# A change to a kernel

A Trainium2 kernel in raw Bass for eight cores. Each change is traced through the code before it is run; then its result is given, and at the end why.

## The inputs

From the reference program:

~~~python
kernel_name = 'mk_seq_preln_d1_jaxref_1024_330d30'
def setup_inputs(seed: int = 0):
    np.random.seed(seed)
    _w = jnp.asarray
    def _L0_attn_setup():
        import jax, jax.numpy as jnp
        import numpy as np
        KEY_DIM = 64
        key = jax.random.key(seed)
        ks = jax.random.split(key, 5)
        B, N, D, H, K, V = (2, 2048, 1024, 16, 64, 64)
        scale = 0.02
        return {'x': jax.random.normal(ks[0], (B, N, D), dtype=jnp.float32), 'query_proj': jax.random.normal(ks[1], (H, K, D), dtype=jnp.float32) * scale, 'key_proj': jax.random.normal(ks[2], (D, K), dtype=jnp.float32) * scale, 'value_proj': jax.random.normal(ks[3], (D, V), dtype=jnp.float32) * scale, 'output_proj': jax.random.normal(ks[4], (D, H, V), dtype=jnp.float32) * scale}
    _L0_attn_in = _L0_attn_setup()
    def _L0_ffn_setup():
        import jax, jax.numpy as jnp
        import numpy as np
        D_MODEL = 1024
        M = 64
        INNER = 16
        key = jax.random.key(seed)
        ks = jax.random.split(key, 9)
        def init(k, shape, fan_in):
            bound = 1.0 / np.sqrt(fan_in)
            return jax.random.uniform(k, shape, jnp.float32, -bound, bound)
        x = jax.random.normal(ks[0], (16, 4096, D_MODEL), dtype=jnp.float32)
        Win = init(ks[1], (D_MODEL, M), D_MODEL)
        bin_ = init(ks[2], (M,), D_MODEL)
        W1 = init(ks[3], (M, INNER), 1)
        b1 = init(ks[4], (M, INNER), 1)
        W2 = init(ks[5], (M, INNER), INNER)
        b2 = init(ks[6], (M,), INNER)
        Wout = init(ks[7], (M, D_MODEL), M)
        bout = init(ks[8], (D_MODEL,), M)
        return {'x': x, 'Win': Win, 'bin_': bin_, 'W1': W1, 'b1': b1, 'W2': W2, 'b2': b2, 'Wout': Wout, 'bout': bout}
    _L0_ffn_in = _L0_ffn_setup()
    _d = {
        "L0_attn_x": _L0_attn_in["x"],
        "L0_attn_query_proj": _L0_attn_in["query_proj"],
        "L0_attn_key_proj": _L0_attn_in["key_proj"],
        "L0_attn_value_proj": _L0_attn_in["value_proj"],
        "L0_attn_output_proj": _L0_attn_in["output_proj"],
        "L0_ffn_Win": _L0_ffn_in["Win"],
        "L0_ffn_bin_": _L0_ffn_in["bin_"],
        "L0_ffn_W1": _L0_ffn_in["W1"],
        "L0_ffn_b1": _L0_ffn_in["b1"],
        "L0_ffn_W2": _L0_ffn_in["W2"],
        "L0_ffn_b2": _L0_ffn_in["b2"],
        "L0_ffn_Wout": _L0_ffn_in["Wout"],
        "L0_ffn_bout": _L0_ffn_in["bout"],
    }
    _x0 = _d["L0_attn_x"]
    _d["L0_attn_x"] = jax.random.normal(jax.random.fold_in(jax.random.key(seed), 1), (4, 4096, 1024), dtype=_x0.dtype)
    del _x0
    return _d
~~~

## The kernel

This version passes the check below. Parts that the changes do not touch are left out, as marked.

~~~python
import contextlib
import numpy as np
import ml_dtypes
import concourse.bass as bass
import concourse.mybir as mybir
from concourse.bass_utils import run_bass_kernel_spmd
from concourse.alu_op_type import AluOpType as ALU
F32 = mybir.dt.float32
BF16 = mybir.dt.bfloat16
AF = mybir.ActivationFunctionType
D = 1024
DCH = 8
NOWN = 2048
NFULL = 4096
NHP = 8
NK = 4
NTW = 512
NTILES = 32
NSLAB = 8
# ... lines 20 to 27 stand in the diff
for _k, _hp, _a, _b in SEGS:
    SEG_AT.append(SEG_AT[-1] + _b - _a)
NG = SEG_AT[-1]
SEG_OF = [s for s in range(len(SEGS)) for _ in range(SEG_AT[s + 1] - SEG_AT[s])]
LAST = NK - 1
GROUPS = [[4 * b + t for t in range(4)] for b in range(LAST)] + [[12, 13], [14, 15]]
GROUP_OF = {t: gi for gi, ts in enumerate(GROUPS) for t in ts}
def last_part(s):
    return SEGS[s][3] == 32
def queries_of(s):
# ... lines 38 to 79 stand in the diff
USES = phase_a_order() + later_order()
# ... lines 81 to 86 stand in the diff
    then_inc = matmul = transpose = tensor_copy = tensor_scalar = tensor_tensor = wait_ge
    scalar_tensor_tensor = bn_stats = bn_aggr = wait_ge
SLOT = 92
SCORES = 22
# ... lines 91 to 103 stand in the diff
    head = {"pe": next(pe), "dve": next(dve)}
    counts = {w: {} for w in ("pe_s", "pe_v", "pe", "dve_s", "dve_v", "dve")}
    def run(which, gen, where):
        counts[where][now[0]] = counts[where].get(now[0], 0) + 1
# ... lines 108 to 119 stand in the diff
    for g in range(-2, NG + 1):
        now[0] = g
        forced = 0
        if g + 2 < NG:
            s = SEG_OF[g + 2]
# ... lines 125 to 135 stand in the diff
        s = SEG_OF[g]
        halves = pv_at(s, g - SEG_AT[s])
        forced += force([("sev", USE_NO["V", (SEGS[s][2] + h // 2) // 4, 0] + 1) for h in halves], "_v")
        pe_lag = min(pe_lag + PIECE * forced, PE_LAG)
# ... lines 140 to 147 stand in the diff
            t += switch + PIECE
            switch = 0
        pe_lag = max(0, pe_lag + t - SLOT)
        room = SLOT + (0 if g + 1 in SEG_AT else DVE_LAG)
        while head["dve"] is not None and ok(head["dve"][0], 1) and dve_lag + head["dve"][1] <= room:
            dve_lag += head["dve"][1]
            run("dve", dve, "dve")
        dve_lag = max(0, dve_lag - SLOT)
    return counts
def build_nc():
    nc = bass.Bass("TRN2", target_bir_lowering=False)
    x_own = nc.dram_tensor("x_own", [NOWN, D], F32, kind="ExternalInput").ap()
    x_oth = nc.dram_tensor("x_oth", [NOWN, D], F32, kind="ExternalInput").ap()
    wq_d = nc.dram_tensor("wq", [NHP, 128, DCH * 128], F32, kind="ExternalInput").ap()
    wk_d = nc.dram_tensor("wk", [128, DCH * 64], F32, kind="ExternalInput").ap()
    wv_d = nc.dram_tensor("wv", [128, DCH * 64], F32, kind="ExternalInput").ap()
    wp_d = nc.dram_tensor("wp", [128, DCH * D], F32, kind="ExternalInput").ap()
    win_d = nc.dram_tensor("win2", [128, DCH * 128], F32, kind="ExternalInput").ap()
    wout_d = nc.dram_tensor("wout2", [128, D], F32, kind="ExternalInput").ap()
# ... lines 167 to 171 left out
    bout_d = nc.dram_tensor("boutbc", [128, D], F32, kind="ExternalInput").ap()
    ident_d = nc.dram_tensor("ident", [128, 128], BF16, kind="ExternalInput").ap()
    out_d = nc.dram_tensor("out", [NOWN, D], F32, kind="ExternalOutput").ap()
    xo_r = x_own.rearrange("(t p) d -> t p d", p=128)
    xt_r = x_oth.rearrange("(t p) d -> t p d", p=128)
    out_r = out_d.rearrange("(t p) d -> t p d", p=128)
    def xtile(i):
        return xo_r[i] if i < OTILES else xt_r[i - OTILES]
    st = contextlib.ExitStack()
    with st:
        def sbuf(name, shape, dt):
            return st.enter_context(nc.sbuf_tensor(name, shape, dt))
        def psum(name, shape):
            return st.enter_context(nc.psum_tensor(name, shape, F32))
        def sem(name):
            return st.enter_context(nc.semaphore("sem_" + name))
        wqb = sbuf("wqb", [128, NHP, DCH, 128], BF16)
        xtra = sbuf("xtra", [128, 4, D], F32)
        wpb = xtra[:, :, :].rearrange("p t d -> p (t d)").bitcast(BF16).rearrange("p (c d) -> p c d", d=D)
        wkb = sbuf("wkb", [128, DCH, 128], BF16)
        wvb = sbuf("wvb", [128, DCH, 64], BF16)
        winb = sbuf("winb", [128, DCH, 128], BF16)
        woutb = sbuf("woutb", [128, D], BF16)
        identb = sbuf("identb", [128, 128], BF16)
        boutbc = sbuf("boutbc_s", [128, D], F32)
        ones1 = sbuf("ones1", [1, 128], F32)
        w1p = sbuf("w1p_s", [128, 8], F32)
        b1p = sbuf("b1p_s", [128, 8], F32)
        b1adj = sbuf("b1adj", [128, 8], F32)
        w2p = sbuf("w2p_s", [128, 8], F32)
        bin2 = sbuf("bin2_s", [128, 1], F32)
        b2h = sbuf("b2h_s", [128, 1], F32)
        mhalf = sbuf("mhalf", [128, 1], F32)
        lnst = sbuf("lnst", [128, 4, 12], F32)
        lnmv = sbuf("lnmv", [128, 4, 2], F32)
        lnve = sbuf("lnve", [128, 4, 1], F32)
        rstd = sbuf("rstd", [128, 4, 1], F32)
        k2t = sbuf("k2t", [128, NFULL], BF16)
        vab = sbuf("vab", [128, 32, 65], BF16)
        r1t = sbuf("r1t", [128, 5, DCH, NTW], BF16)
        qt = sbuf("qt", [128, 2, NHP, NTW], BF16)
# ... lines 213 to 219 stand in the diff
        g2b = sbuf("g2b", [128, NTW], BF16)
        s2sb = sbuf("s2sb", [128, NTW], F32)[:, :]
        hz = [sbuf(f"hz{q}", [128, NTW], F32)[:, :] for q in range(2)]
        hr = [sbuf(f"hr{q}", [128, NTW], F32)[:, :] for q in range(2)]
        gacc = [sbuf(f"gacc{q}", [128, NTW], F32)[:, :] for q in range(2)]
        zt = [hz[0][:, 0:256], hz[0][:, 256:512], hz[1][:, 0:256], hz[1][:, 256:512]]
        warm = sbuf("warm", [128, 1], F32)
        r2t = r1t[:, 4]
        sps = [psum("spa", [128, 1024]), psum("spb", [128, 1024])]
        obk = psum("ob", [128, 1024])
        side = [psum("sda", [128, NTW]), psum("sdb", [128, NTW])]
        osum = obk[:, :].rearrange("p (h x) -> p h x", h=2)[:, :, 0:260]
        idl = sem("ident_load")
        small = sem("small_loads")
        xl = [sem(f"xload{q}") for q in range(4)]
        xtl = [sem(f"xtra_load{q}") for q in range(4)]
        wkl, wvl, wpl, winl, woutl = (sem(n + "_load") for n in ("wk", "wv", "wp", "win", "wout"))
        wql = [sem(f"wq_load{c}") for c in range(NHP)]
        boutl = sem("bout_load")
        ost = [sem(f"ostore{q}") for q in range(4)]
        pset = sem("pool_set")
        wset = sem("warm_set")
        veps = sem("var_eps")
        rsd = sem("rstd_set")
        bad = sem("bout_added")
        b1s = sem("b1adj_set")
        bns = sem("bn_stats")
        agg = sem("ln_aggr")
        nrm = sem("normed")
        sev = sem("side_evac")
        oev = sem("o_evac")
        rcp = sem("z_recip")
        onr = sem("o_normed")
# ... lines 253 to 269 left out
        smd = sem("side_mm")
        wkd = sem("wk_doubled")
        ptr = sem("first_transposed")
        pta = sem("first_transposes_moved_act")
        ptv = sem("first_transposes_moved_dve")
        kmm = sem("first_k_mm")
        kev = sem("first_k_evac")
# ... lines 277 to 282 stand in the diff
            else:
                e.wait_ge(xl[li % 4], 16 * (li // 4 + (li < 4)))
        def xt(li):
            return xtra[:, li - 4, :] if 4 <= li < 8 else xbuf[:, li % 4, :]
        def wait_ev(e, n):
            if n >= 0:
                e.wait_ge(sev, n + 1)
        kbank = [sps[1][:, 512:640], obk[:, 0:128]]
        qbank = [obk[:, 512 + 128 * i:640 + 128 * i] for i in range(3)] + [sps[1][:, 0:128]]
        def pe_side(te, note):
# ... lines 293 to 312 stand in the diff
                        r = te.matmul(bank[:], wkb[:, j, :], r1t[:, slab_buf(a), j, :],
                                      start=(j == 0), stop=(j == DCH - 1))
                elif kind == "V":
                    yield [free]
                    if a == 0:
                        te.wait_ge(wvl, 16)
                    wait_ev(te, n - 2)
                    for sl in range(4):
                        if sl:
                            yield []
                        for j in range(DCH):
                            r = te.matmul(bank[:, sl * 64:(sl + 1) * 64],
                                          r1t[:, slab_buf(a), j, sl * 128:(sl + 1) * 128],
                                          wvb[:, j, :], start=(j == 0), stop=(j == DCH - 1))
                elif kind == "Q":
                    yield [free]
                    if a == 0:
                        te.wait_ge(wql[b], 16)
                    wait_ev(te, n - 2)
                    for j in range(DCH):
                        if j:
                            yield []
                        r = te.matmul(bank[:], wqb[:, b, j, :], r1t[:, a, j, :],
                                      start=(j == 0), stop=(j == DCH - 1))
                elif kind == "ot":
                    yield [free, ("onr", 8 * a + b + 1)]
                    wait_ev(te, n - 2)
                    te.wait_ge(onr, 8 * a + b + 1)
                    view = bank[:, :].bitcast(BF16)
                    for c in range(4):
                        r = te.transpose(view[:, c * 128:(c + 1) * 128], on[:, b % 2, c, :], identb[:])
# ... lines 344 to 355 stand in the diff
                        r = te.matmul(bank[:], ot[:, blk % 2, c, t * 128:(t + 1) * 128],
# ... lines 357 to 366 stand in the diff
                        w = 128 * len(GROUPS[a])
                        r = te.matmul(bank[:, 0:w], winb[:, j, :], r2t[:, j, 0:w],
                                      start=(j == 0), stop=(j == DCH - 1))
                else:
                    gi, t = GROUP_OF[a], a % 4
                    yield [free, ("g2c", gi + 1)]
                    if a == 0 and b == 0:
# ... lines 374 to 376 left out
                    r = te.matmul(bank[:], g2b[:, t * 128:(t + 1) * 128],
                                  woutb[:, b * 512:(b + 1) * 512], start=True, stop=True)
                r.then_inc(smd, 1)
                note("smd", n + 1)
        def pv_half(te, s, h):
            k, hp, a, b = SEGS[s]
            n = SEG_AT[s + 1] - SEG_AT[s]
            i, hd = h // 2, h % 2
            g = SEG_AT[s] + i
# ... lines 386 to 392 left out
        def ln_stats_a(v, li):
            q = li % 4
            wait_x(v, li)
            v.bn_stats(lnst[:, q, 0:6], xt(li)[:, 0:512])
        def ln_stats_b(v, li):
            q = li % 4
            v.bn_stats(lnst[:, q, 6:12], xt(li)[:, 512:1024]).then_inc(bns, 1)
            v.wait_ge(bns, li + 1)
            v.bn_aggr(lnmv[:, q, :], lnst[:, q, :]).then_inc(agg, 1)
        def ln_stats(v, li):
            ln_stats_a(v, li)
            ln_stats_b(v, li)
# ... lines 405 to 442 stand in the diff
                                  bank[:, 0:256].rearrange("p (m d) -> p m d", d=64)).then_inc(sev, 1)
# ... lines 444 to 467 stand in the diff
                else:
                    t = a % 4
                    xh = xbuf[:, t, b * 512:(b + 1) * 512]
                    v.tensor_tensor(xh, xh, bank[:], op=ALU.add).then_inc(sev, 1)
                    note("sev", n + 1)
                    yield [], 70
                    v.wait_ge(sev, n + 1)
                    if a == 0 and b == 0:
# ... lines 476 to 486 stand in the diff
                    v.wait_ge(sev, n + 1)
                    ln_stats_a(v, li)
# ... lines 489 to 500 stand in the diff
                    for p in range(8):
                        yield [], 60
                        z, hh = hz[p % 2][:, 0:w], hr[p % 2][:, 0:w]
                        ga, gb = gacc[p % 2][:, 0:w], gacc[(p + 1) % 2][:, 0:w]
                        v.tensor_scalar(z, s2sb[:, 0:w], w1p[:, p:p + 1], b1adj[:, p:p + 1],
                                        op0=ALU.mult, op1=ALU.add).then_inc(ffn, 1)
                        yield [], 60
# ... lines 508 to 510 left out
                        if p:
                            yield [], 75
                            v.wait_ge(ffn, f + 2 * p + 2)
                        if p == 1:
                            v.scalar_tensor_tensor(ga, hr[0][:, 0:w], b2h[:], hh, op0=ALU.add,
                                                   op1=ALU.add).then_inc(gac, 1)
                        elif 1 < p < 7:
                            v.wait_ge(gac, 6 * a + p - 1)
                            v.tensor_tensor(ga, gb, hh, op=ALU.add).then_inc(gac, 1)
                        elif p == 7:
                            v.wait_ge(gac, 6 * a + 6)
                            v.tensor_tensor(g2b[:, 0:w], gb, hh, op=ALU.add).then_inc(g2c, 1)
                    note("g2c", a + 1)
        counts = pace(pe_side, dve_side)
        def run(gen, n):
            for _ in range(n):
                next(gen, None)
        block = st.enter_context(nc.Block())
        @block.tensor
        def _(te):
            gen = pe_side(te, lambda *a: None)
            next(gen)
            te.wait_ge(idl, 16)
            for step in range(5):
                if step < 4:
                    te.wait_ge(nrm, step + 1)
                    if step >= 2:
                        te.wait_ge(pta, step - 1)
# ... lines 539 to 545 stand in the diff
                    continue
                if i < 3:
                    te.wait_ge(pta, i + 1)
                else:
                    te.wait_ge(ptv, 1)
                if i == 0:
                    te.wait_ge(wql[0], 16)
                for j in range(DCH):
                    r = te.matmul(qbank[i], wqb[:, 0, j, :], r1t[:, 0, j, i * 128:(i + 1) * 128],
                                  start=(j == 0), stop=(j == DCH - 1))
                if i >= 2:
                    r.then_inc(qmm, 1)
                if i == 0:
                    te.wait_ge(wkd, 1)
                if i >= 2:
                    te.wait_ge(kev, i - 1)
                for j in range(DCH):
# ... lines 563 to 572 stand in the diff
                    r = g + 2 - SEG_AT[s]
                    if r == 0 and s > 0:
                        wait_ev(te, max(USE_NO.get(q, -1) for q in queries_of(s)))
                    if s == 0:
                        te.wait_ge(kev, min(r + 2, 4))
                    elif k == 0 and hp == 0 and (a + r) % 4 == 0:
                        wait_ev(te, USE_NO["K", (a + r) // 4, 0])
# ... lines 580 to 582 left out
                    for hh in range(2):
                        rows = slice(64 * hh, 64 * hh + 64)
                        if k < LAST:
                            q = qt[rows, k % 2, hp, :]
                        else:
                            i, q0 = hp % 4, 256 * (hp // 4)
                            q = qt[rows, k % 2, 2 * i:2 * i + 2, q0:q0 + 256]
                        mm = te.matmul(sps[g % 2][:, hh * 512:(hh + 1) * 512],
                                       k2t[rows, mc * 128:(mc + 1) * 128], q, start=True, stop=True)
                    mm.then_inc(smm, 1)
                else:
                    te.wait_ge(ex, g + 1)
                run(gen, counts["pe_v"].get(g, 0))
                if g >= 0:
                    s = SEG_OF[g]
                    k, hp, a, b = SEGS[s]
                    for h in pv_at(s, g - SEG_AT[s]):
                        if h == 0 and s > 0:
                            before = SEGS[s - 1]
                            if before[0] == 0:
                                te.wait_ge(oev, s)
                            else:
                                te.wait_ge(onr, 8 * before[0] + before[1] + 1)
                        if k == 0 and hp == 0 and h % 8 == 0:
                            wait_ev(te, USE_NO["V", (a + h // 2) // 4, 0])
                        pv_half(te, s, h)
                run(gen, counts["pe"].get(g, 0))
            run(gen, 1 << 20)
            wait_ev(te, USE_NO["ot", LAST, NHP - 1])
            for t in GROUPS[-1]:
                for h in range(2):
                    for c in (NHP - 2, NHP - 1):
                        r = te.matmul(sps[t % 2][:, h * 512:(h + 1) * 512],
                                      ot[:, LAST % 2, c, t % 4 * 128:(t % 4 + 1) * 128],
                                      wpb[:, c, h * 512:(h + 1) * 512], start=(c == NHP - 2),
                                      stop=(c == NHP - 1))
                r.then_inc(opt, 1)
            for n, t in enumerate(GROUPS[-1]):
                te.wait_ge(xad, n + 1)
                for h in range(2):
                    te.matmul(sps[t % 2][:, h * 512:(h + 1) * 512], ones1[:],
                              boutbc[0:1, h * 512:(h + 1) * 512], start=True, stop=False)
# ... lines 625 to 631 stand in the diff
            te.wait_ge(rtv, 1)
            for j in range(DCH):
                r = te.matmul(obk[:, 0:256], winb[:, j, :], r2t[:, j, 256:512],
                              start=(j == 0), stop=(j == DCH - 1))
            r.then_inc(s2t, 1)
            te.wait_ge(g2c, len(GROUPS))
            for t in GROUPS[-1]:
# ... lines 639 to 642 left out
        def o_out(v, s):
            k, hp, a, b = SEGS[s]
            v.wait_ge(pvd, s + 1)
            if k == 0:
                if a == 0:
                    v.tensor_copy(oacc[:, hp], osum).then_inc(oev, 1)
                else:
                    v.tensor_tensor(oacc[:, hp], oacc[:, hp], osum, op=ALU.add).then_inc(oev, 1)
            if last_part(s):
                n = 8 * k + hp
                src = oacc[:, hp] if k == 0 else osum
# ... lines 654 to 659 stand in the diff
                                    src[:, :, :, 0:64], zrec[:, n % 2].to_broadcast([128, 2, 4, 64]),
                                    op=ALU.mult)
                r.then_inc(onr, 1)
        @block.vector
        def _(v):
            ln_stats(v, 0)
            ln_stats(v, 1)
            ln_norm(v, 0)
            ln_norm(v, 1)
# ... lines 669 to 675 stand in the diff
                          side[1][:, :].bitcast(BF16).rearrange("p (j t) -> p j t", t=128)).then_inc(ptv, 1)
            v.wait_ge(qmm, 1)
            v.tensor_copy(qt[:, 0, 0, 0:384], obk[:, 512:896]).then_inc(qev, 1)
            v.wait_ge(qmm, 2)
            v.tensor_copy(qt[:, 0, 0, 384:512], qbank[3]).then_inc(qev, 1)
            gen = dve_side(v, lambda *a: None)
            next(gen)
            for g in range(-2, NG + 1):
                run(gen, counts["dve_s"].get(g, 0))
                if g > 0 and g in SEG_AT:
                    o_out(v, SEG_AT.index(g) - 1)
                if g == SEG_AT[32]:
                    v.wait_ge(small, 16 * 5)
                    v.scalar_tensor_tensor(b1adj[:], w1p[:], bin2[:], b1p[:], op0=ALU.mult, op1=ALU.add)
                run(gen, counts["dve_v"].get(g, 0))
                run(gen, counts["dve"].get(g, 0))
            run(gen, 1 << 20)
            for n, t in enumerate(GROUPS[-1]):
                li = NTILES + t
                v.wait_ge(opt, n + 1)
                v.tensor_tensor(xbuf[:, t % 4, :], xbuf[:, t % 4, :], sps[t % 2][:], op=ALU.add).then_inc(xad, 1)
                v.wait_ge(xad, n + 1)
                ln_stats(v, li)
                ln_norm(v, li)
            v.wait_ge(rtt, 2)
            v.tensor_copy(r2t[:, :, 384:512], side[1][:, :].bitcast(BF16).rearrange("p (j t) -> p j t", t=128)
                          ).then_inc(rtv, 1)
            for p in range(8):
                v.wait_ge(rel, p + 1)
                dst = g2b[:, 256:512] if p == 7 else gacc[p % 2][:, 0:256]
                if p == 0:
                    v.tensor_scalar(dst, zt[p % 4], w2p[:, p:p + 1], b2h[:], op0=ALU.mult,
                                    op1=ALU.add).then_inc(gtl, 1)
                else:
                    v.wait_ge(gtl, p)
                    v.scalar_tensor_tensor(dst, zt[p % 4], w2p[:, p:p + 1], gacc[(p + 1) % 2][:, 0:256],
                                           op0=ALU.mult, op1=ALU.add).then_inc(g2c if p == 7 else gtl, 1)
            for t in GROUPS[-1]:
                for h in range(2):
                    v.wait_ge(fot, 2 * (t - GROUPS[-1][0]) + h + 1)
                    xh = xbuf[:, t % 4, h * 512:(h + 1) * 512]
                    v.tensor_tensor(xh, xh, sps[t % 2][:, h * 512:(h + 1) * 512], op=ALU.add).then_inc(oad, 1)
        @block.scalar
        def _(sc):
# ... lines 720 to 723 left out
            for step in range(5):
                if step < 3:
                    sc.wait_ge(ptr, step + 1)
                    sc.activation(r1t[:, 0, :, step * 128:(step + 1) * 128],
                                  side[step % 2][:, :].bitcast(BF16).rearrange("p (j t) -> p j t", t=128),
                                  AF.Copy).then_inc(pta, 1)
                i = step - 1
# ... lines 731 to 737 left out
            sc.activation(r2t[:, :, 256:384], side[0][:, :].bitcast(BF16).rearrange("p (j t) -> p j t", t=128),
# ... lines 739 to 745 left out
            for n, t in enumerate(GROUPS[-1]):
                sc.wait_ge(oad, 2 * n + 2)
                sc.dma_start(out_r[t][:, 512:1024], xbuf[:, t % 4, 512:1024]).then_inc(osa, 16)
            sc.wait_ge(osa, 32)
        def rstd_of(e, li):
            q = li % 4
            e.wait_ge(agg, li + 1)
            e.tensor_scalar(lnve[:, q, :], lnmv[:, q, 1:2], EPS, None, op0=ALU.add).then_inc(veps, 1)
            e.wait_ge(veps, li + 1)
            e.tensor_tensor(rstd[:, q, :], lnve[:, q, :], mhalf[:], op=ALU.pow).then_inc(rsd, 1)
        @block.gpsimd
        def _(e):
            e.dma_start(wkb[:, :, 0:64], wk_d.rearrange("p (j m) -> p j m", m=64)).then_inc(wkl, 16)
            e.dma_start(wqb[:, 0], wq_d[0].rearrange("p (j m) -> p j m", m=128)).then_inc(wql[0], 16)
            e.memset(warm[:], 0.0).then_inc(wset, 1)
            e.memset(mhalf[:], -0.5)
            e.memset(ones1[:], 1.0)
            e.memset(vab[:, :, 64:65], 1.0).then_inc(pset, 1)
            e.wait_ge(pset, 1)
            for i in range(NTILES):
# ... lines 766 to 774 stand in the diff
                    e.wait_ge(nrm, 8)
                    e.dma_start(wpb, wp_d.rearrange("p (c d) -> p c d", d=D)).then_inc(wpl, 16)
            for ts in GROUPS[:-1]:
                for t in ts:
                    rstd_of(e, NTILES + t)
# ... lines 780 to 815 stand in the diff
            e.wait_ge(osp, 32)
    return nc
_NC_CACHE = {}
def _get_nc():
    if "nc" not in _NC_CACHE:
        _NC_CACHE["nc"] = build_nc()
    return _NC_CACHE["nc"]
def host_prep(inputs):
# ... lines 824 to 837 left out
    def chunks(w):
        return np.ascontiguousarray(w.reshape(DCH, 128, -1).transpose(1, 0, 2).reshape(128, -1))
    wq = Wq.transpose(2, 0, 1).reshape(DCH, 128, NHP, 128)
    common = {
        "wq": np.ascontiguousarray(wq.transpose(2, 1, 0, 3).reshape(NHP, 128, D)),
        "wk": chunks(Wk),
        "wv": chunks(Wv),
        "wp": chunks(Wp.transpose(1, 2, 0).reshape(D, D)),
# ... lines 846 to 852 left out
        "boutbc": np.ascontiguousarray(np.broadcast_to(bout, (128, D))),
# ... lines 854 to 856 left out
    for c in range(8):
# ... lines 858 to 861 left out
        in_maps.append(m)
    return in_maps
def kernel(**inputs):
    in_maps = host_prep(inputs)
    nc = _get_nc()
    res = run_bass_kernel_spmd(nc, in_maps, core_ids=list(range(8)))
# ... lines 868 to 872 left out
~~~

## The check

Each version is built for the chip and then run in the instruction-level simulator with its race detector on. The run must end, and the outputs must be finite and agree with the reference within bounds. A version can fail by a data race, a semaphore race, a deadlock, NaN or inf, wrong values, a read of memory that it has not written, or a refusal by the build. The simulator fills memory that was never written with NaN and refuses most reads of bytes that still belong to an earlier tile.

## Change 1, to the kernel above

~~~diff
--- before.py
+++ after.py
@@ -20,8 +20,8 @@
 OTILES = 16
 EPS = 1e-5
 NPT = 8
-SEGS = [(0, 0, 0, 4), (0, 1, 0, 4), (0, 0, 4, 8), (0, 1, 4, 8)]
-SEGS += [(0, hp, 0, 8) for hp in range(2, NHP)]
+SEGS = [(0, hp, 4 * sl, 4 * sl + 4) for sl in range(2) for hp in range(4)]
+SEGS += [(0, hp, 0, 8) for hp in range(4, NHP)]
 SEGS += [(0, hp, 4 * sl, 4 * sl + 4) for sl in range(2, NSLAB) for hp in range(NHP)]
 SEGS += [(k, hp, 0, 32) for k in range(1, NK) for hp in range(NHP)]
 SEG_AT = [0]
@@ -38,42 +38,39 @@
     k, i, a, b = SEGS[s]
     return [("Q", k, c) for c in ([i] if k < LAST else [2 * (i % 4), 2 * (i % 4) + 1])]
 def pv_at(s, r):
-    if SEGS[s][0] > 0 and r < 4:
-        return [[], [], [0, 1, 2, 3], [4, 5, 6, 7]][r]
-    return list(range(2 * r - 2, 2 * r + 2)) if r % 2 else []
+    d = 1 if SEGS[s][0] == 0 else 2
+    if r < d:
+        return []
+    if r < 3 * d:
+        return list(range(3 * (r - d), 3 * (r - d) + 3))
+    return [2 * r, 2 * r + 1]
 def phase_a_order():
-    def slab(s):
-        return [("tr", i, 0) for i in range(4 * s, 4 * s + 4)] + [("K", s, 0)]
     def q(k, *chunks):
         return [("Q", k, c) for c in chunks]
-    o = [("V", 0, 0)] + q(0, 1) + slab(1) + [("V", 1, 0)]
-    o += q(0, 2, 3, 4, 5, 6, 7)
+    o = [("V", 0, 0)] + q(0, 1, 2, 3) + [("K", 1, 0), ("V", 1, 0)] + q(0, 4, 5, 6, 7)
     for s in range(2, NSLAB):
-        o += slab(s) + [("V", s, 0)]
-    return o + q(1, 0) + [("ot", 0, hp) for hp in range(NHP - 1)]
+        o += [("K", s, 0), ("V", s, 0)]
+    return o + q(1, 0)
 def output_parts(b):
     op = [[("op", 4 * b + t, h) for h in range(2)] for t in range(4)]
-    rt = [("rt", 4 * b + t, 0) for t in range(4)]
     fo = [("fo", 4 * b + t, h) for t in range(4) for h in range(2)]
-    return [op[0], op[1], rt[0:1] + op[2], rt[1:2] + op[3], rt[2:4], [("s2", b, 0)], fo[0:4], fo[4:8]]
+    return op + [[], [("s2", b, 0)], fo[0:4], fo[4:8]]
 def later_order():
     queries = [("Q", 1, c) for c in range(1, NHP)] + [("Q", k, c) for k in (2, 3) for c in range(NHP)]
     o = []
     for p in range(24):
         k, i = 1 + p // NHP, p % NHP
         if i == 0:
-            o += [("ot", k - 1, NHP - 1)]
             parts = output_parts(k - 1)
         for _ in range(1 + p % 2):
             o += [queries.pop(0)] if queries else []
-        o += [("ot", k, i - 1)] if i else []
         if k < LAST:
             o += parts[i]
         elif i < 4:
             o += parts[2 * i] + parts[2 * i + 1]
         else:
             o += [[("op", 12, 0), ("op", 12, 1), ("op", 13, 0), ("op", 13, 1)],
-                  [("rt", 12, 0), ("rt", 13, 0), ("s2", 3, 0)],
+                  [("s2", 3, 0)],
                   [("fo", t, h) for t in (12, 13) for h in range(2)],
                   [("oq", t, h) for t in (14, 15) for h in range(2)]][i - 4]
     return o + [("ot", LAST, NHP - 1)]
@@ -81,6 +78,18 @@
 USE_NO = {u: n for n, u in enumerate(USES)}
 def slab_buf(s):
     return s if s < 4 else 4 if s % 2 == 0 else 0
+def heads_moved(n):
+    k = 8 * LAST
+    return 16 * (n // 2 + 1) if n < k else 16 * (k // 2) + 32 * ((n - k) // 2 + 1)
+def transposes_after(p):
+    k, i = 1 + p // NHP, p % NHP
+    o = []
+    if k < LAST:
+        o += [("rt", 4 * (k - 1) + i - 1)] if 1 <= i <= 4 else []
+    else:
+        o += [("rt", 4 * (k - 1) + t) for t in {0: [0], 1: [1, 2], 2: [3]}.get(i, [])]
+        o += [("rt", t) for t in {4: [12], 5: [13]}.get(i, [])]
+    return o + ([("ot", k, i)] if p < 23 else [])
 class Dry:
     def wait_ge(self, *a, **k):
         return self
@@ -91,13 +100,14 @@
 SWITCH = 20
 HALF = 12
 PIECE = 22
-PE_LAG = 45
+PE_LAG = 25
 DVE_LAG = 40
+TR_LAG = 6
 def pace(pe_side, dve_side):
     at = {}
     now = [-2]
-    def note(name, value):
-        at[name, value] = now[0]
+    def note(name, value, later=0):
+        at[name, value] = now[0] + later
     def ok(need, lag):
         return all(v <= 0 or at.get((name, v), 1 << 30) <= now[0] - lag for name, v in need)
     pe, dve = pe_side(Dry(), note), dve_side(Dry(), note)
@@ -108,12 +118,12 @@
         head[which] = next(gen, None)
     def force(want, where):
         n = 0
-        while not ok(want, 0):
-            if head["pe"] is not None and ok(head["pe"], 0):
+        while not ok(want, -TR_LAG):
+            if head["pe"] is not None and ok(head["pe"], -TR_LAG):
                 run("pe", pe, "pe" + where)
                 n += 1
             else:
-                assert head["dve"] is not None and ok(head["dve"][0], 0), (now, head)
+                assert head["dve"] is not None and ok(head["dve"][0], -TR_LAG), (now, head)
                 run("dve", dve, "dve" + where)
         return n
     pe_lag = dve_lag = 0
@@ -125,11 +135,14 @@
             mc = SEGS[s][2] + g + 2 - SEG_AT[s]
             want = [("sev", USE_NO.get(q, -1) + 1) for q in queries_of(s)]
             want.append(("sev", USE_NO.get(("K", mc // 4, 0), -1) + 1))
+            if g == -2:
+                want.append(("sev", USE_NO["V", 0, 0] + 1))
             forced += force(want, "_s")
         ends = [s for s in range(len(SEGS)) if g == SEG_AT[s + 1]]
         for s in ends:
             if last_part(s):
                 note("onr", 8 * SEGS[s][0] + SEGS[s][1] + 1)
+                note("otd", 8 * SEGS[s][0] + SEGS[s][1] + 1, TR_LAG)
             dve_lag += 110 if last_part(s) else 75
         if g < 0 or g >= NG:
             continue
@@ -140,8 +153,6 @@
         t = SCORES + HALF * len(halves) + (SWITCH if halves or forced else 0)
         switch = 0 if halves or forced else SWITCH
         while head["pe"] is not None and ok(head["pe"], 1):
-            if not halves and SEGS[s][0] > 0 and g - SEG_AT[s] > 1:
-                break
             if pe_lag + t + switch + PIECE - SLOT > PE_LAG:
                 break
             run("pe", pe, "pe")
@@ -213,7 +224,7 @@
         ot = sbuf("ot", [128, 2, NHP, NTW], BF16)
         ptu = sbuf("ptu", [128, NPT, 1024], BF16)
         xbuf = sbuf("xbuf", [128, 4, D], F32)
-        r1u = sbuf("r1u", [128, 2, D], BF16)
+        r1u = sbuf("r1u", [128, 4, D], BF16)
         oacc = sbuf("oacc", [128, NHP, 2, 260], F32)
         zrec = sbuf("zrec", [128, 2, 2, 4, 1], F32)
         on = sbuf("on", [128, 2, 4, 128], BF16)
@@ -277,6 +288,8 @@
         qmm = sem("first_q_mm")
         qev = sem("first_q_evac")
         pvd = sem("pv_mm")
+        trl = [sem(f"tile_transposed{q}") for q in range(4)]
+        otl = [sem(f"heads_transposed{q}") for q in range(2)]
         def wait_x(e, li):
             if 4 <= li < 8:
                 e.wait_ge(xtl[li - 4], 16)
@@ -293,20 +306,11 @@
             for n, (kind, a, b) in enumerate(USES):
                 bank = side[n % 2]
                 free = ("sev", n - 1)
-                if kind in ("tr", "rt"):
-                    li = a if kind == "tr" else NTILES + a
-                    yield [free, ("nrm", li + 1)]
+                if kind == "K":
+                    yield [free, ("trd", 4 * a + 4)]
                     wait_ev(te, n - 2)
-                    te.wait_ge(nrm, li + 1)
-                    view = bank[:, :].bitcast(BF16)
-                    for j in range(DCH):
-                        if j == 4:
-                            yield []
-                        r = te.transpose(view[:, j * 128:(j + 1) * 128],
-                                         r1u[:, li % 2, j * 128:(j + 1) * 128], identb[:])
-                elif kind == "K":
-                    yield [("sev", n)]
-                    wait_ev(te, n - 1)
+                    for q in range(4):
+                        te.wait_ge(trl[q], 16 * a)
                     for j in range(DCH):
                         if j:
                             yield []
@@ -344,12 +348,13 @@
                 elif kind in ("op", "oq"):
                     blk, t = a // 4, a % 4
                     heads = NHP if kind == "op" else NHP - 2
-                    done = USE_NO["ot", blk, {0: NHP - 1, 12: 3, 14: 6}[a // 2 * 2 if blk == LAST else 0]]
-                    yield [free, ("sev", done + 1)]
+                    done = 8 * blk + ({12: 3, 14: 6}[a // 2 * 2] if blk == LAST else NHP - 1)
+                    yield [free, ("otd", done + 1)]
                     if a == 0 and b == 0:
                         te.wait_ge(wpl, 16)
                     wait_ev(te, n - 2)
-                    wait_ev(te, done)
+                    te.wait_ge(otl[done % 2], heads_moved(done))
+                    te.wait_ge(otl[1 - done % 2], heads_moved(done - 1))
                     for c in range(heads):
                         if c:
                             yield []
@@ -357,10 +362,13 @@
                                       wpb[:, c, b * 512:(b + 1) * 512],
                                       start=(c == 0), stop=(c == heads - 1))
                 elif kind == "s2":
-                    yield [("sev", n)]
+                    li = NTILES + GROUPS[a][-1]
+                    yield [free, ("trd", li + 1)]
                     if a == 0:
                         te.wait_ge(winl, 16)
-                    wait_ev(te, n - 1)
+                    wait_ev(te, n - 2)
+                    for t in GROUPS[a]:
+                        te.wait_ge(trl[t % 4], 16 * ((NTILES + t) // 4))
                     for j in range(DCH):
                         if j:
                             yield []
@@ -405,38 +413,34 @@
         def ln_norm(v, li):
             q = li % 4
             v.wait_ge(rsd, li + 1)
-            if 2 <= li < 6:
-                v.wait_ge(ptr, li - 1)
-            v.tensor_scalar(r1u[:, li % 2, :], xt(li), lnmv[:, q, 0:1], rstd[:, q, :],
+            if 4 <= li < 8:
+                v.wait_ge(ptr, li - 3)
+            elif li >= 8:
+                v.wait_ge(trl[q], 16 * (li // 4 - 1))
+            v.tensor_scalar(r1u[:, q, :], xt(li), lnmv[:, q, 0:1], rstd[:, q, :],
                             op0=ALU.subtract, op1=ALU.mult).then_inc(nrm, 1)
         def dve_side(v, note):
-            stats, norms = 5, 4
-            note("agg", stats)
+            stats = norms = 4
             late = []
             for n, (kind, a, b) in enumerate(USES):
-                if kind not in ("op", "rt", "s2", "fo"):
-                    ahead = [u[1] for u in USES[n:n + 4] if u[0] == "tr"]
-                    while ahead and stats <= ahead[-1]:
+                ahead = [4 * u[1] + 3 for u in USES[n:n + 6] if u[0] == "K" and n]
+                while ahead and norms <= ahead[0]:
+                    if stats <= min(norms + 1, NTILES - 1):
                         yield [], 70
                         ln_stats_a(v, stats)
                         yield [], 90
                         ln_stats_b(v, stats)
                         stats += 1
                         note("agg", stats)
-                    ahead = [u[1] for u in USES[n:n + 2] if u[0] == "tr"]
-                    while ahead and norms <= ahead[-1]:
+                    else:
                         yield [("agg", norms + 1)], 82
                         ln_norm(v, norms)
                         norms += 1
-                        note("nrm", norms)
+                        note("trd", norms, TR_LAG)
                 bank = side[n % 2]
                 yield [("smd", n + 1)], 42 if kind in ("V", "ot") else 70
                 v.wait_ge(smd, n + 1)
-                if kind == "tr":
-                    v.tensor_copy(r1t[:, slab_buf(a // 4), :, (a % 4) * 128:(a % 4 + 1) * 128],
-                                  bank[:, :].bitcast(BF16).rearrange("p (j t) -> p j t", t=128)
-                                  ).then_inc(sev, 1)
-                elif kind == "K":
+                if kind == "K":
                     v.tensor_copy(k2t[:, a * 512:(a + 1) * 512], bank[:]).then_inc(sev, 1)
                 elif kind == "V":
                     v.tensor_copy(vab[:, 4 * a:4 * a + 4, 0:64],
@@ -444,24 +448,16 @@
                 elif kind == "Q":
                     v.tensor_copy(qt[:, a % 2, b, :], bank[:]).then_inc(sev, 1)
                 elif kind == "ot":
-                    src = bank[:, :].bitcast(BF16)[:, 0:512]
-                    if a < LAST:
-                        v.tensor_copy(ot[:, a % 2, b, :], src).then_inc(sev, 1)
-                    else:
-                        i, q0 = b % 4, 256 * (b // 4)
-                        v.tensor_copy(ot[:, a % 2, 2 * i:2 * i + 2, q0:q0 + 256],
-                                      src.rearrange("p (c t) -> p c t", c=2)).then_inc(sev, 1)
+                    i, q0 = b % 4, 256 * (b // 4)
+                    v.tensor_copy(ot[:, a % 2, 2 * i:2 * i + 2, q0:q0 + 256],
+                                  bank[:, :].bitcast(BF16)[:, 0:512].rearrange("p (c t) -> p c t", c=2)
+                                  ).then_inc(sev, 1)
                 elif kind in ("op", "oq"):
                     t = a % 4
                     if b == 0:
                         wait_x(v, NTILES + a)
                     xh = xbuf[:, t, b * 512:(b + 1) * 512]
                     v.tensor_tensor(xh, xh, bank[:], op=ALU.add).then_inc(sev, 1)
-                elif kind == "rt":
-                    t = a % 4
-                    v.tensor_copy(r2t[:, :, t * 128:(t + 1) * 128],
-                                  bank[:, :].bitcast(BF16).rearrange("p (j t) -> p j t", t=128)
-                                  ).then_inc(sev, 1)
                 elif kind == "s2":
                     w = 128 * len(GROUPS[a])
                     v.tensor_copy(s2sb[:, 0:w], bank[:, 0:w]).then_inc(sev, 1)
@@ -476,11 +472,11 @@
                         v.wait_ge(boutl, 16)
                     v.tensor_tensor(xh, xh, boutbc[:, b * 512:(b + 1) * 512], op=ALU.add).then_inc(bad, 1)
                 note("sev", n + 1)
-                if late and kind != "rt":
+                if late:
                     li = late.pop()
                     yield [("agg", li + 1)], 82
                     ln_norm(v, li)
-                    note("nrm", li + 1)
+                    note("trd", li + 1, TR_LAG)
                 if kind == "op" and b == 1:
                     li = NTILES + a
                     yield [], 70
@@ -489,12 +485,12 @@
                     yield [], 90
                     ln_stats_b(v, li)
                     note("agg", li + 1)
-                    late.append(li)
-                if kind == "rt" and late:
-                    li = late.pop()
-                    yield [("agg", li + 1)], 82
-                    ln_norm(v, li)
-                    note("nrm", li + 1)
+                    if n + 1 < len(USES) and USES[n + 1][0] == "op":
+                        late.append(li)
+                    else:
+                        yield [("agg", li + 1)], 82
+                        ln_norm(v, li)
+                        note("trd", li + 1, TR_LAG)
                 if kind == "s2":
                     f = 16 * a
                     v.wait_ge(sev, n + 1)
@@ -539,7 +535,7 @@
                     view = side[step % 2][:, :].bitcast(BF16)
                     for j in range(DCH):
                         r = te.transpose(view[:, j * 128:(j + 1) * 128],
-                                         r1u[:, step % 2, j * 128:(j + 1) * 128], identb[:])
+                                         r1u[:, step, j * 128:(j + 1) * 128], identb[:])
                     r.then_inc(ptr, 1)
                 i = step - 1
                 if i < 0:
@@ -563,10 +559,11 @@
                     r = te.matmul(kbank[i % 2], wkb[:, j, :], r1t[:, 0, j, i * 128:(i + 1) * 128],
                                   start=(j == 0), stop=(j == DCH - 1))
                 r.then_inc(kmm, 1)
-            te.wait_ge(pset, 1)
-            te.wait_ge(qev, 2)
             for g in range(-2, NG):
                 run(gen, counts["pe_s"].get(g, 0))
+                if g == -2:
+                    te.wait_ge(pset, 1)
+                    te.wait_ge(qev, 2)
                 if g + 2 < NG:
                     s = SEG_OF[g + 2]
                     k, hp, a, b = SEGS[s]
@@ -625,7 +622,7 @@
                 te.wait_ge(nrm, NTILES + t + 1)
                 view = side[n][:, :].bitcast(BF16)
                 for j in range(DCH):
-                    r = te.transpose(view[:, j * 128:(j + 1) * 128], r1u[:, t % 2, j * 128:(j + 1) * 128],
+                    r = te.transpose(view[:, j * 128:(j + 1) * 128], r1u[:, t % 4, j * 128:(j + 1) * 128],
                                      identb[:])
                 r.then_inc(rtt, 1)
             te.wait_ge(rta, 1)
@@ -654,6 +651,8 @@
                 src = src.rearrange("p h (c e) -> p h c e", e=65)
                 if k == 0:
                     v.wait_ge(oev, s + 1)
+                if n >= 2:
+                    v.wait_ge(otl[n % 2], heads_moved(n - 2))
                 v.reciprocal(zrec[:, n % 2], src[:, :, :, 64:65]).then_inc(rcp, 1)
                 v.wait_ge(rcp, n + 1)
                 r = v.tensor_tensor(on[:, n % 2].rearrange("p c (h e) -> p h c e", h=2),
@@ -669,7 +668,6 @@
             ln_stats(v, 2)
             ln_norm(v, 2)
             ln_stats(v, 3)
-            ln_stats(v, 4)
             ln_norm(v, 3)
             v.wait_ge(ptr, 4)
             v.tensor_copy(r1t[:, 0, :, 384:512],
@@ -766,9 +764,8 @@
                 rstd_of(e, i)
                 if i == 2:
                     e.dma_start(wvb[:], wv_d.rearrange("p (j m) -> p j m", m=64)).then_inc(wvl, 16)
-                if 2 <= i <= NHP:
-                    e.dma_start(wqb[:, i - 1], wq_d[i - 1].rearrange("p (j m) -> p j m", m=128)
-                                ).then_inc(wql[i - 1], 16)
+                for c in {2: [1], 3: [2, 3], 5: [4], 6: [5], 7: [6], 8: [7]}.get(i, []):
+                    e.dma_start(wqb[:, c], wq_d[c].rearrange("p (j m) -> p j m", m=128)).then_inc(wql[c], 16)
                 if i == 20:
                     e.dma_start(winb[:], win_d.rearrange("p (j m) -> p j m", m=128)).then_inc(winl, 16)
                     e.dma_start(woutb[:], wout_d).then_inc(woutl, 16)
@@ -780,36 +777,71 @@
                 for t in ts:
                     e.wait_ge(bad, 2 * t + 2)
                     e.dma_start(out_r[t], xbuf[:, t % 4, :]).then_inc(ost[t % 4], 16)
+                for t in ts:
+                    if t + 4 < OTILES:
+                        e.wait_ge(ost[t % 4], 16 * (t // 4 + 1))
+                        e.dma_start(xbuf[:, t % 4, :], xo_r[t + 4]).then_inc(xl[t % 4], 16)
             for t in GROUPS[-1]:
                 rstd_of(e, NTILES + t)
             for q in range(4):
                 e.wait_ge(ost[q], 16 * (NK if q < 2 else NK - 1))
+        def tile_transpose(e, li, dst):
+            e.wait_ge(nrm, li + 1)
+            e.dma_start_transpose(dst, r1u[:, li % 4, :]).then_inc(trl[li % 4], 16)
+        def head_transpose(e, k, i):
+            n = 8 * k + i
+            if i == 0 and k >= 2:
+                wait_ev(e, USE_NO["op", 4 * (k - 2) + 3, 1])
+            e.wait_ge(onr, n + 1)
+            if k < LAST:
+                e.dma_start_transpose(ot[:, k % 2, i, :].rearrange("p (c t) -> p c t", c=4),
+                                      on[:, n % 2].rearrange("p c t -> p (c t)")).then_inc(otl[n % 2], 16)
+            else:
+                q0 = 256 * (i // 4)
+                for c in range(2):
+                    e.dma_start_transpose(
+                        ot[:, k % 2, 2 * (i % 4) + c, q0:q0 + 256].rearrange("p (c t) -> p c t", c=2),
+                        on[:, n % 2, 2 * c:2 * c + 2].rearrange("p c t -> p (c t)")).then_inc(otl[n % 2], 16)
         @block.sync
         def _(e):
             e.dma_start(identb[:], ident_d).then_inc(idl, 16)
             for i in range(4):
                 e.dma_start(xbuf[:, i, :], xtile(i)).then_inc(xl[i], 16)
             for i in range(4, 8):
-                wait_x(e, i - 3)
+                wait_x(e, i - 2)
                 e.dma_start(xt(i), xtile(i)).then_inc(xtl[i - 4], 16)
-            for i in range(8, NTILES):
-                e.wait_ge(nrm, i - 7 if i < 12 else i - 3)
+            for i in range(8, 12):
+                e.wait_ge(nrm, i - 7)
                 e.dma_start(xt(i), xtile(i)).then_inc(xl[i % 4], 16)
-                if i == 12:
+            for i in range(4, NTILES):
+                sl = i // 4
+                if sl in (5, 6, 7) and i % 4 == 0:
+                    wait_ev(e, max(n for n, u in enumerate(USES) if u[0] in "KVQ" and u[1] == (0 if u[0] == "Q" else sl - 2)
+                                   and (u[0] != "Q" or sl == 5)))
+                tile_transpose(e, i, r1t[:, slab_buf(sl), :, i % 4 * 128:i % 4 * 128 + 128])
+                if 8 <= i < NTILES - 4:
+                    e.dma_start(xt(i + 4), xtile(i + 4)).then_inc(xl[i % 4], 16)
+                elif i >= NTILES - 4:
+                    e.dma_start(xbuf[:, i % 4, :], xo_r[i % 4]).then_inc(xl[i % 4], 16)
+                if i == 10:
                     e.dma_start(w1p[:], w1p_d).then_inc(small, 16)
                     e.dma_start(b1p[:], b1p_d).then_inc(small, 16)
                     e.dma_start(w2p[:], w2p_d).then_inc(small, 16)
                     e.dma_start(bin2[:], bin2_d).then_inc(small, 16)
                     e.dma_start(b2h[:], b2h_d).then_inc(small, 16)
-                if i == 24:
+                if i == 20:
                     e.dma_start(boutbc[:], bout_d).then_inc(boutl, 16)
-            for t in range(4):
-                e.wait_ge(nrm, NTILES - 3 + t)
-                e.dma_start(xbuf[:, t, :], xo_r[t]).then_inc(xl[t], 16)
-            for k in range(1, NK):
-                for t in range(4):
-                    e.wait_ge(ost[t], 16 * k)
-                    e.dma_start(xbuf[:, t, :], xo_r[4 * k + t]).then_inc(xl[t], 16)
+            for hp in range(NHP):
+                head_transpose(e, 0, hp)
+            for p in range(24):
+                for u in transposes_after(p):
+                    if u[0] == "ot":
+                        head_transpose(e, u[1], u[2])
+                    else:
+                        t = u[1]
+                        if t == GROUPS[GROUP_OF[t]][0]:
+                            wait_ev(e, USE_NO["s2", GROUP_OF[t] - 1, 0] if t else USE_NO["V", 6, 0])
+                        tile_transpose(e, NTILES + t, r2t[:, :, t % 4 * 128:t % 4 * 128 + 128])
             for n, t in enumerate(GROUPS[-1]):
                 e.wait_ge(oad, 2 * n + 1)
                 e.dma_start(out_r[t][:, 0:512], xbuf[:, t % 4, 0:512]).then_inc(osp, 16)
~~~

### Trace

1. Hunks in order.
 - SEGS: slab 0/1 segments for heads 0-3, full 0-8 for heads 4-7.
 - `pv_at`: new PV placement. `phase_a_order`, `output_parts`, `later_order`: "tr", "rt" and most "ot" uses disappear.
 - `heads_moved`, `transposes_after`: counts for `otl`, and the order of the SP transposes.
 - `pace`: PE_LAG 25, TR_LAG 6, `later` notes, `force` with a negative lag, "otd", and removal of a `break`.
 - `r1u` grows to 4 slots (4 KiB more per partition). `trl[4]` and `otl[2]` are new.
 - `pe_side`: K, op and s2 wait on `trl`/`otl`.
 - `ln_norm`, `dve_side`: slot q = li % 4, "trd" notes, stats/norm order.
 - PE prologue: `pset`/`qev` waits move; transposes read the new `r1u` slots.
 - `o_out`: wait on `otl`. `ln_stats(v, 4)` leaves the prologue.
 - Pool: weight load order, and xbuf reloads. SP: DMA transposes for tiles and heads, in one fixed order.

2. New operands. `e.dma_start_transpose(dst, r1u[:, li % 4, :])` is bf16, 128 partitions, destination SBUF, issued from SP. The Trainium skill's DMA page allows a transpose only on SP/ACT, with 2-byte data, and warns of two transposing streams. All of these come from SP, so there is one stream. Closed.

3. `pv_at` for k >= 1: d = 2, so r = 0, 1 give none, r = 2..5 give halves 0-11, r = 6..31 give 2r, 2r+1, ending at 63. That is 64 halves. For k = 0 and length 4: r = 1, 2 give 0-5, r = 3 gives 6, 7. Closed.

4. `trl` counts. Tiles 4, 8, ..., 28 increment `trl[0]` seven times. K(a) waits 16*a: K(1) needs one, K(7) seven. `s2` of group 0 waits 16*((32+t)//4) = 128, which is eight: seven tiles plus rt. Group 3 waits 16*11 = 7+4. `ln_norm(li)` waits 16*(li//4-1), so the preceding transpose from the slot has landed before it is overwritten, and two DMAs on one `trl` never overlap. Closed.

5. `otl` counts. Head 7: 16*(3+1) = 64 from heads 1, 3, 5, 7. Head 27: 192+64 = 256 from twelve single DMAs and heads 25, 27 at 32 each. `o_out` waits for n-2 before writing `on[:, n % 2]`. Closed by `v.wait_ge(otl[n % 2], heads_moved(n - 2))`.

6. `r1t` reuse. Slab 5 goes to buffer 0 after all Q(0,*) and K/V 3; slab 6 to buffer 4 after K/V 4; slab 7 after K/V 5. `r2t` is buffer 4: t = 0 waits V(6). Does this stall? DVE normalises slab a+1 before evacuating V(a), when K(a) and V(a-1) are out. Transposes of slab a need only slab a-2. The load of tile i+4 follows transpose i, and stats run at most one tile ahead. Phase A closes.

7. xbuf: loads of 8-11 wait `nrm` 1-4; later loads follow the `nrm` wait inside `tile_transpose(i)`. Pool reloads t+4 after `ost[t % 4]` reaches 16*(t//4+1). `xl` totals match li//4. Closed.

8. SP order in phase k = 1. `transposes_after(p)` gives: p=0: head 8; p=1: rt 0, head 9; p=2: rt 1, head 10; p=3: rt 2, head 11; p=4: rt 3, head 12. Each head runs `e.wait_ge(onr, n + 1)`, a blocking wait on the SP sequencer. So rt 3 is issued only after `onr` reaches 12. That increment comes from `o_out` of segment (1,3), which needs `v.wait_ge(pvd, s + 1)`, hence all 64 PV halves of segment p = 3 on PE.
 Question: can PE meet the wait of `("s2", 0, 0)` on rt 3 earlier than those halves?

9. PE program order comes from `pace`. The gate is `yield [free, ("trd", li + 1)]` with li = 35, and "trd" is noted at `ln_norm` plus TR_LAG 6. It contains nothing about the heads ahead of rt 3 on SP. So the position must be computed.
 Uses before s2(0), from `later_order`, starting at op(0,0), eight pieces each: p=0: op0, 16; p=1: two Q + op1, 32; p=2: one Q + op2, 24; p=3: two Q + op3, 32; p=4: one Q, 8; p=5: two Q, 16. Total 128.

10. Rates. A slot has SLOT 92. With two halves, t = 22+24+20 = 66 and 26 are left, at 22 per piece. r = 0, 1 leave 92-22-20 = 50 each; r = 2..5 leave 14 each. A segment leaves 100+56+26*26 = 832, about 37.8 pieces. Let G be the first slot of segment (1,0). op(0,0) needs ("otd", 8), noted at G+6, so with lag 1 it starts at G+7. Q(1,1) precedes it and fits in slots G..G+6, whose room is 182.
 - Segment p=0 from r=7: 25*26 = 650, plus the permitted lag 25, about 30 pieces.
 - p=1: about 68. p=2: about 106.
 - p=3 needs about 22 more, 484 units: r 0-5 give 156, the other 328 take about 13 slots, so r is about 18-19.
 PE therefore reaches s2(0) near G+115, while segment p=3 runs to G+127.

11. Is another gate holding s2(0) back? op(3,1) is piece 104, near G+94. DVE then costs 70 for the evacuation, 70+90 for stats and 82 for the norm: about four slots. The next use is Q(1,7), so the norm is immediate. "trd" 36 is noted by about G+105, before G+115. `free` asks for use n-2; a use takes nearly seven slots on average against that DVE work, so it does not bind. `force` can only pull uses earlier. The removed `break` for slots without halves does not bear here, since halves exist from r = 2. Margin: about twelve slots, some fifteen pieces.

12. The cycle. PE, inside segment p=3 at r near 19, executes `te.wait_ge(trl[t % 4], 16 * ((NTILES + t) // 4))`; for t = 3 that is `trl[3]` >= 128, holding 112. SP stands in `head_transpose(e, 1, 3)` at `onr` >= 12. DVE's `o_out` for head 11 waits for `pvd`, whose halves lie after the s2 wait on PE. No engine moves.

13. Remaining places. Group 2: rt 11 stands behind head 25, whose `onr` comes at slot 64 of phase 3, while s2(2) becomes ready near slot 71; that one clears. Group 3: rt 13 stands behind head 28, and s2(3) comes after slot 32 of p = 20; clear. `ot[:, k % 2]` reuse is held by the wait on op(4(k-2)+3, 1). The moved `qev` wait still precedes the first scores, and V(0)'s `side[0]` was freed by `pta` 3.

14. Weighing. Buffers and counts close. The one fault is the PE/SP/DVE cycle of step 12; it is fixed in program order, so every timing meets it. No earlier race was found. Forecast: the run stops in deadlock during the second query block.

Verdict before the run: it deadlocks (chance of passing: 10 in 100).

### Result

The version deadlocked.

~~~text
DeadlockException: Deadlock detected!
simulate(): machine quiescent with 5 timeline(s) still parked — deadlock:
  Core 0: PE waits for SP, SP waits for DVE, DVE waits for PE.
  Core 0: PE is stuck at I-5001 (EventSemaphore, just before kernel.py:376): sem_tile_transposed3 (Sem171) is 112 and must be >= 128. SP I-16473 (DmaTransposeAnt, kernel.py:790) would add 16, but comes 3 instructions after I-16470, where SP is stuck; 2 more instructions would add to it.
  Core 0: SP is stuck at I-16470 (EventSemaphore, just before kernel.py:797): sem_o_normed (Sem140) is 11 and must be >= 12. DVE I-13349 (TensorTensor, kernel.py:658) would add 1, but comes 18 instructions after I-13331, where DVE is stuck; 20 more instructions would add to it.
  Core 0: DVE is stuck at I-13331 (EventSemaphore, just before kernel.py:463): sem_side_mm (Sem158) is 40 and must be >= 41. PE I-5075 (Matmult, kernel.py:376) would add 1, but comes 74 instructions after I-5001, where PE is stuck; 70 more instructions would add to it.
  Core 0: ACT is stuck at I-14740 (EventSemaphore, just before kernel.py:734): sem_s_mm (Sem157) is 374 and must be >= 375. PE I-5005 (Matmult, kernel.py:587) would add 1, but comes 4 instructions after I-5001, where PE is stuck; 649 more instructions would add to it.
  Core 0: PL is stuck at I-16225 (EventSemaphore, just before kernel.py:779): sem_bout_added (Sem132) is 0 and must be >= 2. DVE I-13389 (TensorTensor, kernel.py:473) would add 1, but comes 58 instructions after I-13331, where DVE is stuck; 27 more instructions would add to it.
~~~

## Trying a fix

Step 12 found this cycle: PE holds at `sem_tile_transposed3` 112 of 128, SP before rt 3 at `sem_o_normed` 11 of 12, DVE at `sem_side_mm` 40 of 41. `transposes_after` must put rt 3 ahead of head 11, and block k = 2 likewise.

~~~diff
--- before.py
+++ after.py
@@ -86,5 +86,5 @@
     o = []
     if k < LAST:
-        o += [("rt", 4 * (k - 1) + i - 1)] if 1 <= i <= 4 else []
+        o += [("rt", 4 * (k - 1) + t) for t in {1: [0], 2: [1], 3: [2, 3]}.get(i, [])]
     else:
         o += [("rt", 4 * (k - 1) + t) for t in {0: [0], 1: [1, 2], 2: [3]}.get(i, [])]
~~~

SP then needs only heads 8 to 10 before rt 3; head 10 is normalised at G+96, ahead of PE's s2(0) near G+115. Head 11 now follows norm 36, near G+105, but is first needed by `o_out` of head 13 at G+192, so no reverse cycle forms. Counts and buffers stay the same. The last block keeps its order, with thinner margins, and a fault after this stop may still be hidden. Chance of passing: 77 in 100.

The patched version stopped with an error in the simulator.

~~~text
RuntimeError: Attempt to update semaphore #102 sem_xload0 in software dma but it must start at 0 and instead its value is 128
~~~

### A second try, on top of the first

The first fault is gone and one that it hid now shows: the run gets past the deadlock to Pool's first reload. `xl[0]`, `sem_xload0`, has by then counted eight SP loads: tiles 0, 8, 12, 16, 20, 24 and 28, then `xo_r[0]`, so 8 * 16 = 128. Change 1 moved the reload of `xo_r[t + 4]` from SP to Pool but kept `.then_inc(xl[t % 4], 16)`. A Pool DMA has software-made descriptors, and its semaphore must be 0 at its first such use; the Trainium skill's DMA page asks for a dedicated semaphore that starts at 0. All four slots share the slip. A repair has to supply four semaphores for Pool's reloads and send `wait_x` to them from li = 36: slot counts 16, 32, 48 for li // 4 = 9, 10, 11. This keeps the reloads on Pool, clear of SP's ordered transposes.

~~~diff
--- before.py
+++ after.py
@@ -291,9 +291,12 @@
         trl = [sem(f"tile_transposed{q}") for q in range(4)]
         otl = [sem(f"heads_transposed{q}") for q in range(2)]
+        xrl = [sem(f"xreload{q}") for q in range(4)]
         def wait_x(e, li):
             if 4 <= li < 8:
                 e.wait_ge(xtl[li - 4], 16)
+            elif li < NTILES + 4:
+                e.wait_ge(xl[li % 4], 16 * (li // 4 + (li < 4)))
             else:
-                e.wait_ge(xl[li % 4], 16 * (li // 4 + (li < 4)))
+                e.wait_ge(xrl[li % 4], 16 * (li // 4 - NTILES // 4))
         def xt(li):
             return xtra[:, li - 4, :] if 4 <= li < 8 else xbuf[:, li % 4, :]
@@ -781,5 +784,5 @@
                     if t + 4 < OTILES:
                         e.wait_ge(ost[t % 4], 16 * (t // 4 + 1))
-                        e.dma_start(xbuf[:, t % 4, :], xo_r[t + 4]).then_inc(xl[t % 4], 16)
+                        e.dma_start(xbuf[:, t % 4, :], xo_r[t + 4]).then_inc(xrl[t % 4], 16)
             for t in GROUPS[-1]:
                 rstd_of(e, NTILES + t)
~~~

Each new semaphore starts at 0 and only Pool's DMAs raise it; tiles 4 to 15 give three reloads per slot, and `wait_x` asks for exactly that count. `xl` ends at 128, which li = 32 to 35 still wait for. Four more semaphores end near number 177 of 256. The other printed Pool DMAs use semaphores of their own. The last two query blocks have not yet run, so a later ordering fault remains the risk. Chance of passing: 80 in 100.

The patched version passed the check.

The pass confirms both repairs together: `rt` 3 ahead of head 11 clears the stop, and `xrl` starts at 0 for Pool. The patched version was not run on a chip. Head 11 now also waits for norm 36, and block k = 2 likewise. "Step 12 found this cycle" holds, but step 12 put DVE at `pvd`, not `sem_side_mm`. The gate `("trd", li + 1)` still ignores heads queued on SP, so each group of `rt` transposes, the reordered ones included, rests on its slot margin.

## Why change 1 failed

The deciding rule comes from the code and the first message: an unmet wait blocks every later instruction of its queue. Before the change the `rt` transposes were uses in `USES`, so PE issued them itself, in order before `s2`, and no head's `onr` on another queue could stand between. The unmet waits are in the program, so a chip would hang too; the Trainium skill's hang page names unsatisfiable semaphore waits as a cause (not run).

The second fault has its rule from the second message: a semaphore counted by a software DMA must be 0 at its first use there. Before the change all printed loads on `xl` came from SP.

The trace in hindsight. Steps 8 to 11 decided the first result. Step 12 misplaces DVE: the message has it parked at the evacuation of s2(0), before `o_out` for head 11. That evacuation and `pvd` alike need PE to pass its s2 wait, so the verdict stands. Recounted: k = 0 has 256 slots, so G+115 is 371, which fits `sem_s_mm` at 374.

Step 13 checked groups 2 and 3 but left out group 1, whose order was the same as group 0's; the patched line mends both. The patch leaves the order of groups 2 and 3 as it was, and the last run got past them. Step 7 counted `xl` rightly but closed it without asking which engine raises it, SP or Pool. That was the second fault, so step 14's "The one fault" is false.

To carry over. When work moves to another engine's queue in a hand-written fixed order, compare that order with where the slot planner places the consumers. A planner gate that notes only the producer misses blocking waits queued ahead of the transfer. When a DMA moves to Pool, whose descriptors software makes, check that its semaphore is still 0 at the first such use, as well as checking its total.
